# A change to a kernel

A Trainium2 kernel in raw Bass. Each change is traced through the code before it is run; then its result is given, and at the end why.

## The inputs

From the reference program:

~~~python
kernel_name = 'mk_gnn_ffn_d2_gnn_r16_ad7b88'
~~~

The reference program's inputs, by name, type and shape:

~~~text
x: float32 [6250, 256]
src: int32 [100000]
dst: int32 [100000]
edge_weight: float32 [100000]
L0_gnn_W: float32 [256, 256]
L0_gnn_bias: float32 [256]
L0_gnn_gamma: float32 [256]
L0_gnn_beta: float32 [256]
L0_ffn_attention_mask: float32 [8, 1, 1, 256]
L0_ffn_wr: float32 [256, 1]
L0_ffn_br: float32 [1]
L0_ffn_w1: float32 [256, 1024]
L0_ffn_b1: float32 [1024]
L0_ffn_w2: float32 [1024, 256]
L0_ffn_b2: float32 [256]
L1_gnn_W1: float32 [256, 256]
L1_gnn_b1: float32 [256]
L1_gnn_W2: float32 [256, 256]
L1_gnn_b2: float32 [256]
L1_gnn_eps: float32 [1]
L1_gnn_offset: float32 [256]
L1_gnn_scale: float32 [256]
L1_ffn_Wr: float32 [256, 8]
L1_ffn_br: float32 [8]
L1_ffn_ln_g: float32 [8, 256]
L1_ffn_ln_b: float32 [8, 256]
L1_ffn_W1: float32 [8, 256, 1024]
L1_ffn_b1: float32 [8, 1024]
L1_ffn_W2: float32 [8, 1024, 256]
L1_ffn_b2: float32 [8, 256]
~~~

## The kernel

This version passes the check below. Parts that the changes do not touch are left out, as marked.

~~~python
from contextlib import ExitStack, contextmanager
import concourse.bass as bass
from concourse import mybir
ALU = mybir.AluOpType
ACT = mybir.ActivationFunctionType
AX = mybir.AxisListType
F32 = mybir.dt.float32
I32 = mybir.dt.int32
U32 = mybir.dt.uint32
F32R = mybir.dt.float32r
BF16 = mybir.dt.bfloat16
P = 128
# ... lines 13 to 18 left out
EP = 125
EJ = E // EP
GC = 20
NG = EJ // GC
EG = 5
BLK = 6 * GC
NBLK = -(-EJ // BLK)
RUN = 8
TP, TB = 50, 25
RUNS_D = -(-(GC * EP + NT * (RUN - 1)) // (RUN * P))
SLOT_C = RUNS_D * RUN
BIG = 8192
CHUNKS = -(-(E + NT * (RUN - 1)) // P)
SLOTS = CHUNKS + NT - 1
TRASH = P * CHUNKS
RECORDS = TRASH + RUNS_D * P * RUN
# ... lines 35 to 43 left out
NE = 8
# ... lines 45 to 52 left out
assert EP * EJ == E and NG * GC == EJ and RUNS_D * RUN * P < BIG and CHUNKS % GSEM == 0 and SLOTS % GB == 0 and RING % GSEM == 0 and NT % GROUP == 0 and GROUPS % 2 == 1
LN_EPS = 1e-5
assert E + NT * (RUN - 1) <= NT * GB * P and CHUNKS <= NT * GB and NT - 1 < RING
assert STEPS - 1 >= NT and GB * (STEPS - 1) >= (GB + 1) * (NT - 1)
assert RUN == 8 and P == 128 and RUNS_D <= 4 and NG <= P and NG % EG == 0 and NT <= TP == 2 * TB and NBLK <= 7 and BLK <= P
# ... lines 58 to 75 left out
def build(nc, x, src, dst, edge_weight, g0_w, g0_bias, g0_gamma, g0_beta, f0_wr_in, f0_br, f0_w1, f0_b1_in, f0_w2, f0_b2_in,
          g1_w1, g1_b1, g1_w2, g1_b2, g1_eps, g1_offset, g1_scale, m_wr, m_br, m_g, m_b, m_w1, m_b1, m_w2, m_b2, out):
    dram = lambda name, shape, dt=F32: nc.dram_tensor(name, shape, dt, kind="Internal").ap()
# ... lines 79 to 89 left out
    with ctx:
        def sem(name):
            return ctx.enter_context(nc.semaphore(name))
        def sb(name, shape, dt=F32, at=None):
            return (at or ctx).enter_context(nc.sbuf_tensor(name, shape, dt))
        s = Steps(nc.vector, sem("vector_step"))
        dma_open = sem("indirect_dma_open")
        psum = ctx.enter_context(nc.psum_tensor("psum", [P, 8, BANK], F32))
        X = sb("X", [P, NT + 1, D])
        ident = sb("ident", [P, P])
        columns = sb("columns", [P, P])
        before = sb("before", [P, P])
# ... lines 102 to 146 left out
            steps(dve.tensor_tensor(spread, of[:, :, 1], of[:, :, 4], ALU.subtract))
            steps(dve.scalar_tensor_tensor(spread, spread, 0.25, spread, ALU.mult, ALU.mult))
            steps(dve.tensor_tensor(var, of[:, :, 2], of[:, :, 5], ALU.add))
            steps(dve.scalar_tensor_tensor(var, var, 1.0 / D, spread, ALU.mult, ALU.add))
        def row_moments(dve, steps):
            moments_of(dve, steps, slice(0, NT))
        var_ready, root_ready = sem("var_ready"), sem("root_ready")
        def row_rstd(dve, steps, eps, n):
            dve.tensor_scalar(rstd[:], moments[:, :, 1], eps, None, ALU.add).then_inc(var_ready, 1)
            dve.wait_ge(root_ready, n)
            steps(dve.reciprocal(rstd[:], rstd[:]))
        def row_root(act, n):
            act.wait_ge(var_ready, n)
            act.activation(rstd[:], rstd[:], ACT.Sqrt).then_inc(root_ready, 1)
        def normalise_tile(dve, to, rows, t):
            return dve.tensor_scalar(to, row(rows, t), moments[:, bass.ds(t, 1), 0], rstd[:, bass.ds(t, 1)],
                                     ALU.subtract, ALU.mult)
# ... lines 164 to 169 stand in the diff
            chunk_hot = at_early("chunk_hot", [P, 2, SLOTS], F32, 4 * SLOTS)
            rows = at_early("rows", [P, 7, 2 * P], F32, 6 * SLOTS)
            field_ints = at_early("field_ints", [P, 2, 4 * P], I32, 6 * SLOTS + 14 * P)
            src_i = here("src_i", [P, EJ], I32)
            dst_i = here("dst_i", [P, EJ], I32)
            fields = here("fields", [P, 2, EJ])
            code, w_e = fields[:, 0, :], fields[:, 1, :]
            tile_b = here("tile_b", [P, EJ], BF16)
            tile_i = code.bitcast(I32)
            hot = here("hot", [P, TP, EJ], BF16)
            in_group = here("in_group", [P, EJ])
            group_of = here("group_of", [P, NBLK, NG])
            earlier = here("earlier", [P, BLK])
            ranker, ranker_f = here("ranker", [P, P], BF16), here("ranker_f", [P, P])
            ones_b = here("ones_b", [P, 1], BF16)
            off_edges = here("off_edges", [P, 1])
            col_total = here("col_total", [P, NBLK, TP])
# ... lines 187 to 198 left out
            slot_columns = here("slot_columns", [P, 6, SLOT_COLUMNS])
            slot_rank, slot_tile_f, ring_no, slot_lo, slot_hi, slot_row = (slot_columns[:, f, :] for f in range(6))
            chunk_of_slot = here("chunk_of_slot", [P, SLOT_COLUMNS])
            slot_rows = here("slot_rows", [3 * SLOT_COLUMNS, P], I32)
            shift = here("shift", [P, NT + 1])
            edges = here("edges", [P, 2 * (NT + 1)])
            spread = here("spread", [P, EG, 2 * (NT + 1)])
            slot_no = here("slot_no", [P, SLOT_COLUMNS])
            run_no = here("run_no", [P, RUNS_D])
            over = here("over", [P, EJ])
            passed = over[:, 0:SLOT_COLUMNS * NT].rearrange("p (k t) -> p k t", t=NT)
            passed_of = over[:, SLOT_COLUMNS * NT:2 * SLOT_COLUMNS * NT].rearrange("p (k t) -> p k t", t=NT)
            ring_start = here("ring_start", [P, CHUNKS // RING])
            moved = here("moved", [P, EG, RUNS_D])
            place = here("place", [P, NG, RUNS_D], I32)
            slot_i, row_i, high_i, column_i = (here(w, [P, 2, GC], I32) for w in ("slot_i", "row_i", "high_i", "column_i"))
            to_row = here("to_row", [P, 2, GC, P])
# ... lines 216 to 222 stand in the diff
            minus_mean = here("minus_mean", [P, NT])
            small_i = value[:].rearrange("p u j f c -> p (u j f c)").bitcast(I32)[:, 0:2 * P + NBLK * NG]
            zero = to_row[:].rearrange("p u j q -> p (u j q)")
            words = 2 * RECORDS // P
            by_row = records.rearrange("(r f) -> r f", f=2)
            src_in, rest_in = sem("src_in"), sem("dst_and_weight_in")
            x_loaded = sem("x_loaded")
            pads_set = sem("pads_set")
            iota_done = sem("iota_done")
            zero_set = sem("zero_set")
            records_clear = sem("records_clear")
            consts_done, hot_done = sem("consts_done"), sem("hot_done")
            counts_made, counts_kept = sem("counts_made"), sem("counts_kept")
            COLUMN_TOTALS, SAME_GROUP, GROUP_TOTALS, SUMS_OVER_GROUPS, RANKED_TILES, FIRSTS, BASES = 1, 2, 3, 5, 7, 8, 9
            COLUMNS_KEPT, GROUPS_KEPT, RUNS_KNOWN = 1, 2, 3
            hi_kept, lo_kept, bases_moved = sem("base_hi_kept"), sem("base_lo_kept"), sem("bases_moved")
            map_ready, map_turned, map_kept = sem("map_ready"), sem("map_turned"), sem("map_kept")
            map_moved, map_in, bounds_spread = sem("map_moved"), sem("map_in"), sem("slot_bounds_spread")
            tiles_ordered = sem("tiles_ordered")
            RANKS_KNOWN, FIRSTS_KNOWN = 1, 2
            spread_ready, edges_spread, placed = sem("spread_ready"), sem("edges_spread"), sem("placed")
            ranked, slots_read = sem("ranked"), sem("slots_read")
            to_row_ready = sem("to_row_ready")
            permuted, across_kept, turned, rec_kept = (sem(w) for w in ("permuted", "across_kept", "records_turned", "rec_kept"))
# ... lines 247 to 253 stand in the diff
                return psum[0:TP, 4 + b // 4, b % 4 * BLK:b % 4 * BLK + columns_of(b)]
            def chunk_groups(k):
# ... lines 256 to 263 stand in the diff
                return range(first, min(NT, first + XN_PER)) if g >= XN_FROM else range(0)
            @block.sync
            def _(sp):
                sp.dma_start(src_i[0:EP, :], src.rearrange("(p j) -> p j", j=EJ)).then_inc(src_in, 16)
                sp.dma_start(dst_i[0:EP, :], dst.rearrange("(p j) -> p j", j=EJ)).then_inc(rest_in, 16)
                sp.dma_start(w_e[0:EP], edge_weight.rearrange("(p j) -> p j", j=EJ)).then_inc(rest_in, 16)
                sp.wait_ge(pads_set, 1)
                sp.dma_start(X[:, 0:NT - 1, :], by_node(x)).then_inc(x_loaded, 16)
                sp.dma_start(X[0:NLAST, NT - 1, :], x[(NT - 1) * P:N, :]).then_inc(x_loaded, 16)
                sp.wait_ge(zero_set, 1)
                sp.dma_start(records.rearrange("(q c) -> q c", q=P), zero[:, 0:words]).then_inc(records_clear, 16)
                sp.wait_ge(hi_kept, 2)
                sp.dma_start(hot[EP:EP + 1, :, :], base_hi[0:TP, :]).then_inc(bases_moved, 16)
                sp.wait_ge(lo_kept, 2)
                sp.dma_start(hot[EP + 1:EP + 2, :, :], base_lo[0:TP, :]).then_inc(bases_moved, 16)
                for t in range(NT):
                    sp.wait_ge(xn_ready, t + 1)
                    sp.dma_start(table[0][t * P:(t + 1) * P, :], xn[:, t % 4, :]).then_inc(stored[t % 4], 16)
                sp.wait_ge(map_kept, 1)
# ... lines 283 to 289 left out
                for u in range(2):
                    sp.wait_ge(scattered[u], 16 * RUNS_D * (NG // 2))
                for u in range(4):
                    sp.wait_ge(stored[u], 16 * (NT // 4 + (u < NT % 4)))
                sp.wait_ge(map_in, 64)
            @block.gpsimd
            def _(pool):
                pool.memset(zero, 0.0).then_inc(zero_set, 1)
                pool.iota(small_i[:, 0:P], [[1, P]], base=0, channel_multiplier=0).then_inc(iota_done, 1)
                pool.iota(small_i[:, P:P + 1], [[0, 1]], base=0, channel_multiplier=1).then_inc(iota_done, 1)
                pool.iota(small_i[:, P + 8:P + 8 + SLOT_COLUMNS], [[P, SLOT_COLUMNS]], base=0, channel_multiplier=1).then_inc(iota_done, 1)
                pool.iota(small_i[:, P + 16:P + 16 + RUNS_D], [[P, RUNS_D]], base=0, channel_multiplier=1).then_inc(iota_done, 1)
                pool.iota(small_i[:, 2 * P:2 * P + NBLK * NG], [[-BLK, NBLK], [GC, NG]], base=0, channel_multiplier=-1).then_inc(iota_done, 1)
                pool.iota(tile_i, [[-1, EJ]], base=0, channel_multiplier=GC).then_inc(iota_done, 1)
                pool.wait_ge(records_clear, 16)
                def scatter(g):
                    if g % EG == 0:
                        pool.wait_ge(placed, g // EG + 1)
                    pool.wait_ge(rec_kept, g + 1)
                    if g >= 1:
                        pool.wait_ge(scattered[(g - 1) % 2], 16 * RUNS_D * ((g - 1) // 2 + 1))
                    pool.sem_inc(dma_open, 1)
# ... lines 312 to 318 stand in the diff
            def _(dve):
                dve.memset(X[:, NT - 1:NT + 1, :], 0.0).then_inc(pads_set, 1)
                dve.wait_ge(iota_done, 6)
                s(dve.tensor_copy(columns[:], small_i[:, 0:P]))
                s(dve.tensor_copy(part[:], small_i[:, P:P + 1]))
                s(dve.memset(ones_b[:], 1.0))
                s(dve.memset(hot[0:EP, NT:TP, :], 0.0))
                s(dve.tensor_copy(slot_no[:], small_i[:, P + 8:P + 8 + SLOT_COLUMNS]))
                s(dve.tensor_copy(run_no[:], small_i[:, P + 16:P + 16 + RUNS_D]))
                s(dve.tensor_scalar(ident[:], columns[:], part[:, 0:1], None, ALU.is_equal))
                s(dve.tensor_scalar(before[:], columns[:], part[:, 0:1], None, ALU.is_gt))
                s(dve.memset(ones[:], 1.0))
                s(dve.tensor_scalar(last_nodes[:], part[:], float(NLAST), None, ALU.is_lt))
                group_v = group_of[:].rearrange("p b g -> p (b g)")
                s(dve.tensor_copy(group_v, small_i[:, 2 * P:2 * P + NBLK * NG]))
                s(dve.tensor_scalar(over[:, 0:NBLK * NG], group_v, float(1 - GC), None, ALU.is_ge))
                s(dve.scalar_tensor_tensor(group_v, group_v, 0.0, over[:, 0:NBLK * NG],
                                           ALU.is_le, ALU.mult))
                s(dve.tensor_copy(in_group[0:NG, :], tile_i[0:NG, :]))
                s(dve.tensor_scalar(over[0:NG, :], in_group[0:NG, :], float(1 - GC), None, ALU.is_ge))
# ... lines 339 to 341 left out
                s(dve.scalar_tensor_tensor(ranker_f[:], ident[:], float(BIG), before[:], ALU.mult, ALU.add))
                s(dve.tensor_scalar(off_edges[:], part[:], float(EP), None, ALU.is_ge))
# ... lines 344 to 351 left out
                s(dve.tensor_scalar(tile_i[0:EP, :], src_i[0:EP, :], 7, None, ALU.logical_shift_right))
                s(dve.tensor_copy(tile_b[0:EP, :], tile_i[0:EP, :]))
                for t in range(NT):
                    dve.tensor_scalar(hot[0:EP, t, :], tile_b[0:EP, :], float(t), None, ALU.is_equal).then_inc(hot_done, 1)
# ... lines 356 to 362 left out
                s(dve.tensor_scalar(src_i[0:EP, :], src_i[0:EP, :], P - 1, None, ALU.bitwise_and))
                s(dve.scalar_tensor_tensor(code[0:EP, :], dst_i[0:EP, :], float(P), src_i[0:EP, :], ALU.mult, ALU.add))
# ... lines 365 to 373 left out
                s(dve.tensor_scalar(padded_i[0:NG, :], total[0:NG, 0:NT], float(RUN - 1), None, ALU.add))
# ... lines 375 to 378 left out
                dve.tensor_scalar(run_slot[0:NG, 0:NT], first_run[0:NG, :], float(RUN), None, ALU.mult).then_inc(counts_kept, 1)
                dve.wait_ge(counts_kept, RUNS_KNOWN)
                dve.wait_ge(counts_made, SUMS_OVER_GROUPS)
                s(dve.tensor_scalar(tile_size_wide[0:NT, :], psum[0:NT, 3, 64:64 + P], float(RUN - 1), None, ALU.add))
                s(dve.scalar_tensor_tensor(size_order[0:NT, :], psum[0:NT, 3, 0:NT], 64.0, columns[0:NT, 0:NT], ALU.mult, ALU.add))
                s(dve.scalar_tensor_tensor(own_order[0:NT, :], psum[0:NT, 3, 64:65], 64.0, part[0:NT, :], ALU.mult, ALU.add))
                s(dve.tensor_scalar(smaller[0:NT, :], size_order[0:NT, :], own_order[0:NT, 0:1], 0.0, ALU.is_lt, ALU.add,
                                    accum_out=rank[0:NT, :]))
                dve.tensor_scalar(rank_hot[0:NT, :], columns[0:NT, 0:NT], rank[0:NT, 0:1], None, ALU.is_equal).then_inc(tiles_ordered, 1)
                dve.wait_ge(tiles_ordered, RANKS_KNOWN)
                dve.wait_ge(counts_made, RANKED_TILES)
                s(dve.tensor_copy(size_of_rank[:, 0:NT], psum[:, 3, 192:192 + NT]))
                s(dve.tensor_copy(rank_tile_f[:, 0:NT], psum[:, 3, 256:256 + NT]))
                s(dve.tensor_tensor_scan(end_of_rank[:, 0:NT], ones[:, 0:NT], size_of_rank[:, 0:NT], 0.0, ALU.mult, ALU.add))
                s(dve.tensor_tensor(first_of_rank[:, 0:NT], end_of_rank[:, 0:NT], size_of_rank[:, 0:NT], ALU.subtract))
                s(dve.scalar_tensor_tensor(smaller[0:NT, :], rank_hot[0:NT, :], 1.0, first_of_rank[0:NT, 0:NT], ALU.mult, ALU.mult,
                                           accum_out=tile_first[0:NT, :]))
                dve.tensor_scalar(first_wide[0:NT, :], ident[0:NT, 0:NT], tile_first[0:NT, 0:1], None, ALU.mult).then_inc(tiles_ordered, 1)
                dve.wait_ge(hi_kept, 2)
                dve.wait_ge(counts_made, BASES)
# ... lines 399 to 404 stand in the diff
                s(dve.tensor_tensor(edges[0:NG, NT + 2:2 * NT + 2], shift[0:NG, 1:NT + 1], shift[0:NG, 0:NT], ALU.subtract))
                def spread_edges(k):
                    n = chunk_groups(k)
                    dve.tensor_tensor(spread[0:NG, 0:n, :], edges[0:NG, :].unsqueeze(1).to_broadcast([NG, n, 2 * (NT + 1)]),
                                      ident[0:NG, EG * k:EG * k + n].unsqueeze(2).to_broadcast([NG, n, 2 * (NT + 1)]),
                                      ALU.mult).then_inc(spread_ready, 1)
                def place_runs(k):
                    n = chunk_groups(k)
                    dve.wait_ge(edges_spread, k + 1)
                    of = psum[:, 7, 0:n * 2 * (NT + 1)].rearrange("p (g e) -> p g e", g=n)
                    four = [P, n, RUNS_D, NT + 1]
                    reached = over[:, 0:n * RUNS_D * (NT + 1)].rearrange("p (g d t) -> p g d t", g=n, d=RUNS_D)
                    s(dve.tensor_tensor(reached, of[:, :, 0:NT + 1].unsqueeze(2).to_broadcast(four),
                                        run_no[:].unsqueeze(1).unsqueeze(3).to_broadcast(four), ALU.is_le))
                    s(dve.tensor_tensor(reached, reached, of[:, :, NT + 1:2 * (NT + 1)].unsqueeze(2).to_broadcast(four), ALU.mult))
                    s(dve.tensor_reduce(moved[:, 0:n, :], reached, AX.X, ALU.add))
                    dve.scalar_tensor_tensor(place[:, EG * k:EG * k + n, :], run_no[:].unsqueeze(1).to_broadcast([P, n, RUNS_D]), float(RUN),
# ... lines 422 to 425 left out
                def order_slots():
                    s(dve.tensor_copy(end_i[:], end_of_rank[:, 0:NT]))
                    s(dve.tensor_scalar(end_i[:], end_i[:], 7, None, ALU.logical_shift_right))
                    s(dve.tensor_tensor(last_slot[:], end_i[:], columns[:, 0:NT], ALU.add))
# ... lines 430 to 435 left out
                    s(dve.tensor_tensor(passed, slot_no[:].unsqueeze(2).to_broadcast(wide), last_slot[:].unsqueeze(1).to_broadcast(wide), ALU.is_gt))
                    s(dve.tensor_reduce(slot_rank, passed, AX.X, ALU.add))
                    for f in range(3):
                        s(dve.tensor_tensor(passed_of, passed, rise[:, f, :].unsqueeze(1).to_broadcast(wide), ALU.mult))
# ... lines 440 to 448 left out
                    s(dve.tensor_scalar(ring_start[:], columns[:, 1:1 + rings], float(RING), None, ALU.mult))
                    s(dve.tensor_tensor(past_ring, chunk_of_slot[:].unsqueeze(2).to_broadcast([P, SLOT_COLUMNS, rings]),
                                        ring_start[:].unsqueeze(1).to_broadcast([P, SLOT_COLUMNS, rings]), ALU.is_ge))
# ... lines 452 to 454 left out
                    for h in range(2):
# ... lines 456 to 458 left out
                        s(dve.tensor_scalar(in_slot[:, of], lo, part[:, 0:1], None, ALU.is_le))
                        s(dve.scalar_tensor_tensor(in_slot[:, of], hi, part[:, 0:1], in_slot[:, of], ALU.is_gt, ALU.mult))
                        s(dve.tensor_scalar(chunk_hot[:, 0, of], first, part[:, 0:1], None, ALU.is_equal))
                        s(dve.tensor_scalar(chunk_hot[:, 1, of], first, float(P), part[:, 0:1], ALU.add, ALU.is_equal))
                def read_slots(g):
                    u = g % 2
                    dve.wait_ge(ranked, g + 1)
                    dve.tensor_reduce(slot_i[0:EP, u, :], psum[0:EP, 2 * u:2 * u + 2, 0:GC * TB].rearrange("p b (j t) -> p j b t", t=TB),
                                      AX.XY, ALU.max).then_inc(slots_read, 1)
                for g in range(NG):
                    u = g % 2
                    if u == 0:
                        read_slots(g)
                        read_slots(g + 1)
                        dve.wait_ge(slots_read, g + 2)
                        dve.tensor_scalar(row_i[0:EP], slot_i[0:EP], 3, P - 1, ALU.logical_shift_right, ALU.bitwise_and)
                        s(dve.tensor_scalar(high_i[0:EP], slot_i[0:EP], 7, 3 * RUN, ALU.logical_shift_right, ALU.bitwise_and))
# ... lines 476 to 482 stand in the diff
                                      to_column[0:EP, u, :, :].unsqueeze(1).to_broadcast([EP, 2, GC, SLOT_C]),
                                      fields[0:EP, :, g * GC:(g + 1) * GC].unsqueeze(3).to_broadcast([EP, 2, GC, SLOT_C]), ALU.mult)
                    for q in range(ROW_PIECES):
# ... lines 486 to 492 stand in the diff
                        place_runs(g // EG + 1)
                    if g == NT // STATS_PER - 1:
                        row_moments(dve, s)
                        dve.tensor_scalar(rstd[:], moments[:, :, 1], 1e-5, None, ALU.add).then_inc(var_ready, 1)
                    if g == NT // STATS_PER + 1:
                        dve.wait_ge(root_ready, 1)
                        s(dve.reciprocal(rstd[:], rstd[:]))
                        dve.scalar_tensor_tensor(minus_mean[:], moments[:, :, 0], -1.0, rstd[:], ALU.mult, ALU.mult).then_inc(scale_ready, 1)
                order_slots()
            @block.scalar
            def _(act):
                act.wait_ge(counts_made, BASES)
                act.copy(base_hi[0:TP, 0:4 * BLK], psum[0:TP, 4, 0:4 * BLK]).then_inc(hi_kept, 1)
                act.copy(base_hi[0:TP, 4 * BLK:EJ], psum[0:TP, 5, 0:EJ - 4 * BLK]).then_inc(hi_kept, 1)
                for g in range(NG):
# ... lines 508 to 517 stand in the diff
                        act.wait_ge(scale_ready, 1)
                    for t in tiles_in(g):
                        if t >= 4:
                            act.wait_ge(stored[t % 4], 16 * (t // 4))
                        act.activation(xn[:, t % 4, :], row(X, t), ACT.Identity, bias=minus_mean[:, t:t + 1],
                                       scale=rstd[:, t:t + 1]).then_inc(xn_ready, 1)
                act.wait_ge(map_turned, 1)
                act.copy(slot_rows[:], psum[0:3 * SLOT_COLUMNS, 7, 0:P]).then_inc(map_kept, 1)
            @block.tensor
            def _(pe):
                for t in range(NT):
                    pe.wait_ge(hot_done, t + 1)
                    for b in range(NBLK):
                        ins = pe.matmul(psum[0:columns_of(b), 0, b * 64 + t:b * 64 + t + 1], hot[0:EP, t, b * BLK:b * BLK + columns_of(b)],
                                        ones_b[0:EP, :], start=True, stop=True)
                ins.then_inc(counts_made, 1)
                pe.wait_ge(consts_done, 1)
                pe.matmul(psum[0:BLK, 1, 0:BLK], in_group[0:NG, 0:BLK], in_group[0:NG, 0:BLK], start=True, stop=True).then_inc(counts_made, 1)
# ... lines 536 to 550 left out
                for b in range(NBLK):
                    n = columns_of(b)
                    pe.matmul(base_bank(b), col_total[0:n, b, :], earlier[0:n, 0:n], start=True, stop=False)
                    ins = pe.matmul(base_bank(b), run_slot[0:NG, :], in_group[0:NG, b * BLK:b * BLK + n], start=False, stop=True)
                ins.then_inc(counts_made, 1)
                def edges_of(k):
                    n = chunk_groups(k)
                    pe.wait_ge(spread_ready, k + 1)
                    if k >= 1:
                        pe.wait_ge(placed, k)
                    pe.matmul(psum[:, 7, 0:n * 2 * (NT + 1)], ones[0:NG, :], spread[0:NG, 0:n, :].rearrange("p g e -> p (g e)"),
                              start=True, stop=True).then_inc(edges_spread, 1)
                def rank(g):
                    if g >= 2:
                        pe.wait_ge(slots_read, g - 1)
                    for b in range(2):
                        ins = pe.matmul(psum[:, 2 * (g % 2) + b, 0:GC * TB].rearrange("p (j t) -> p t j", t=TB), ranker[0:EP + 2, :],
                                        hot[0:EP + 2, b * TB:(b + 1) * TB, g * GC:(g + 1) * GC], start=True, stop=True)
# ... lines 569 to 577 stand in the diff
                rank(1)
                for g in range(NG):
                    u = g % 2
                    if u == 0 and g + 2 < NG:
# ... lines 582 to 588 stand in the diff
                        ins = pe.matmul(sums_of(u), value[0:EP, u, j, :, :].rearrange("p f c -> p (f c)"), to_row[0:EP, u, j, :],
                                        start=j == 0, stop=j == GC - 1)
                    ins.then_inc(permuted, 1)
                    if g % EG == 0 and g // EG + 1 < NG // EG:
                        edges_of(g // EG + 1)
                    if g >= 1:
                        turn(g - 1)
                turn(NG - 1)
                pe.wait_ge(map_ready, 1)
                pe.transpose(psum[0:3 * SLOT_COLUMNS, 7, 0:P], slot_columns[:, 0:3, :].rearrange("p f k -> p (f k)"), ident[:]).then_inc(map_turned, 1)
# ... lines 599 to 604 stand in the diff
                                            ident[:, 0:n], start=True, stop=True)
                    ins.then_inc(bounds_spread, 1)
        A = sb("A", [P, 2 * UNITS, D], at=graph)
        complete = sb("complete", [1, STEPS], at=graph)
        finished = sb("finished", [1, STEPS + 1], at=graph)
        finish_tile = sb("finish_tile", [1, STEPS], I32, at=graph)
        def edge_fields(scope, name):
            return (sb(name + "source", [P, CHUNKS], I32, at=scope), sb(name + "local", [P, SLOTS], at=scope), sb(name + "weight", [P, SLOTS], at=scope))
        HB = HM // P
        norm_scope = ctx.enter_context(ExitStack())
        later_fields = -(-nc.sbuf_base // 32) * 32
        later_field = lambda name, columns, dt, before: nc.alloc_sbuf_tensor_at("e1_" + name, [P, columns], dt, offset=later_fields + 4 * before)
        later = (later_field("source", CHUNKS, I32, 0), later_field("local", SLOTS, F32, CHUNKS), later_field("weight", SLOTS, F32, CHUNKS + SLOTS))
        first_here = lambda what, shape, dt=F32: sb("f0_" + what, shape, dt, norm_scope)
        f0_first = first_here("w1", [P, KD * HB * P])
        f0_first_lo = nc.alloc_sbuf_tensor_at("f0_w1_lo", [P, KD * HB * P], F32R, offset=nc.sbuf_base - 4 * KD * HB * P)
        node_stats = sb("node_stats", [P, KD, NT + 1, 6], at=norm_scope)
        assert nc.sbuf_base >= later_fields + 4 * (CHUNKS + 2 * SLOTS)
# ... lines 623 to 628 left out
        class EdgeFields:
            def __init__(self, here):
                self.code_i, self.local_i = field_ints[:, 0, :], field_ints[:, 1, :]
                self.rows_in = [sem("rows_in0"), sem("rows_in1")]
                self.turned, self.slots_turned = sem("fields_turned"), sem("slots_turned")
# ... lines 634 to 649 left out
            def turn(self, pe):
                for b in range(7):
# ... lines 652 to 654 left out
                    ins = pe.transpose(psum[:, b // 4, b % 4 * P:b % 4 * P + n], rows[0:n, b, 0:2 * P:2], ident[0:n, 0:n])
                    if b in (3, 6):
                        ins.then_inc(self.turned, 1)
# ... lines 658 to 666 left out
            def make(self, dve):
                code_i, local_i = self.code_i, self.local_i
                for h, (start, end) in enumerate(self.halves(CHUNKS)):
                    dve.wait_ge(self.turned, h + 1)
# ... lines 671 to 687 left out
        class FinishedTile:
            def __init__(self, here, name):
                self.rows = here("rows", [P, D])
                self.staged, self.turned = sem(name + "staged"), sem(name + "tile_turned")
            def stage(self, act, k, t):
                wait(act, self.turned, k)
                act.copy(self.rows[:], row(A, t)).then_inc(self.staged, 1)
            def turn(self, pe, k, bank_free, times):
                wait(pe, bank_free, times)
                pe.wait_ge(self.staged, k + 1)
                for i in range(KD):
                    ins = pe.transpose(psum[:, 7, i * P:(i + 1) * P], self.rows[:, i * P:(i + 1) * P], ident[:])
                ins.then_inc(self.turned, 1)
        class NodeRows:
            def __init__(self, here):
# ... lines 703 to 706 left out
                self.xt_out, self.across, self.across_out = (sem("g0_" + w) for w in ("xt_out", "across", "across_out"))
# ... lines 708 to 712 left out
            def keep_turned(self, act, k):
                act.wait_ge(self.tile.turned, k + 1)
                act.copy(self.xt[:].rearrange("p k n -> p (k n)"), psum[:, 7, 0:D]).then_inc(self.xt_out, 1)
            def first_product(self, pe, k):
# ... lines 717 to 722 left out
                ins.then_inc(self.across, 1)
            def count(self, dve, k, t):
                dve.wait_ge(self.across, k + 1)
# ... lines 726 to 733 left out
            def keep_across(self, act, k, t):
                act.wait_ge(self.counted, k + 1)
                act.sem_inc(dma_open, 1)
                act.copy(row(A, t), psum[:, 7, D:2 * D]).then_inc(self.across_out, 1)
        class GraphTiles:
# ... lines 739 to 775 left out
            def keep_turned(self, act, k):
                act.wait_ge(self.tile.turned, k + 1)
                act.copy(self.xt[:].rearrange("p k n -> p (k n)"), psum[:, 7, 0:D]).then_inc(self.xt_out, 1)
# ... lines 779 to 854 left out
            def turn_normal(self, pe, k):
                pe.wait_ge(self.normal_ready, k + 1)
                wait(pe, self.normal_out, k)
                for i in range(KD):
                    ins = pe.transpose(psum[:, self.BANK_OF, i * P:(i + 1) * P], self.normal[:, i * P:(i + 1) * P], ident[:])
                ins.then_inc(self.normal_turned, 1)
            def keep_normal_turned(self, act, k):
                act.wait_ge(self.normal_turned, k + 1)
                wait(act, self.scored, k)
                act.copy(self.normal_t[:], psum[:, self.BANK_OF, 0:D]).then_inc(self.normal_out, 1)
# ... lines 865 to 885 left out
        def aggregate(rows, name, through_mlp, source, local, weight):
# ... lines 887 to 889 left out
            with ExitStack() as scope, nc.Block() as block:
                here = lambda what, shape, dt=F32: sb(name + what, shape, dt, scope)
# ... lines 892 to 951 left out
                def _(dve):
                    def make_routes(n, g):
                        for j in range(g * GSEM, (g + 1) * GSEM):
                            ins = dve.tensor_scalar(route[:, (n * GB + j) % (GB + GSEM), :], columns[:], local[:, n * GB + j:n * GB + j + 1],
                                                    weight[:, n * GB + j:n * GB + j + 1], ALU.is_equal, ALU.mult)
# ... lines 957 to 1012 left out
                def _(pe):
# ... lines 1014 to 1018 left out
                    for n in range(STEPS):
                        u = n % 2
                        for g in range(GROUPS_OF):
# ... lines 1022 to 1026 left out
                            _, at = nc.values_load_multi_w_load_instructions(
                                slot_ring[0:1, first:first + GSEM], engines=(mybir.EngineType.PE,), min_val=0, max_val=RING - 1,
                                skip_runtime_bounds_check_because="the ring's places are below its size")
                            for j in range(g * GSEM, (g + 1) * GSEM):
# ... lines 1031 to 1033 left out
                                ins = pe.matmul(sums_of(c), route[:, c % (GB + GSEM), :], row(got, at[j % GSEM]), start=True, stop=True)
# ... lines 1035 to 1114 left out
        assert f0_w1.shape[1] == HM
        token_scope = ctx.enter_context(ExitStack())
        with nc.Block() as block:
            here = lambda what, shape, dt=F32: sb("f0_" + what, shape, dt, token_scope)
# ... lines 1119 to 1147 left out
            normal, turned, kept = sem("ln1_normal"), sem("ln1_turned"), sem("ln1_kept")
# ... lines 1149 to 1170 left out
            class TopK:
                PRODUCTS = 12
                def __init__(self):
                    of = lambda what, shape, dt=F32: here("topk_" + what, shape, dt)
# ... lines 1175 to 1190 left out
                def search(self, dve, s):
# ... lines 1192 to 1203 left out
                    def find(keys, T, at):
                        wide = [P, DIGITS, NT]
                        for d in range(4):
                            unit = float(16 ** (3 - d))
                            s(dve.tensor_scalar(cand[:], columns[:, 1:1 + DIGITS], unit, T[:, 0:1], ALU.mult, ALU.add))
                            s(dve.tensor_tensor(self.reached[:], keys[:].unsqueeze(1).to_broadcast(wide),
                                                cand[:].unsqueeze(2).to_broadcast(wide), ALU.is_ge))
                            dve.tensor_reduce(hits[:], self.reached[:], AX.X, ALU.add).then_inc(counted, 1)
                            dve.wait_ge(counted_all, at + d + 1)
# ... lines 1213 to 1220 left out
                    s(dve.tensor_scalar(equal[:], hi[:], self.T_hi[:, 0:1], None, ALU.is_equal))
# ... lines 1222 to 1224 left out
                    s(dve.tensor_scalar(equal[:], lo[:], self.T_lo[:, 0:1], None, ALU.is_equal))
# ... lines 1226 to 1254 left out
            def _(pe):
                def turn_back(p):
                    pe.wait_ge(active, KD * (1 + -(-p // PER_STEP)))
                    wait(pe, summed, p - 1)
                    for j, t in enumerate(tiles_in(p)):
                        for k in range(KD):
                            ins = pe.transpose(psum[:, BACK[p % 2], j * D + k * P:j * D + (k + 1) * P], A[:, t, k * P:(k + 1) * P], ident[:])
                    ins.then_inc(back, 1)
                def turn(p):
                    pe.wait_ge(normal, tiles_in(p).stop)
                    wait(pe, kept, p)
                    for j in range(len(tiles_in(p))):
                        for k in range(KD):
                            ins = pe.transpose(psum[:, FORTH, j * D + k * P:j * D + (k + 1) * P], normal_of(p)[:, j, k * P:(k + 1) * P], ident[:])
                    ins.then_inc(turned, 1)
# ... lines 1270 to 1327 left out
            def _(act):
# ... lines 1329 to 1336 left out
                def keep_turned(p):
                    act.wait_ge(turned, p + 1)
                    act.copy(pair_of(A, p), psum[:, FORTH, 0:len(tiles_in(p)) * D].rearrange("p (j d) -> p j d", d=D)).then_inc(kept, 1)
                def round_x(m):
                    act.wait_ge(kept, m + 1)
                    wait(act, hid, HB * (m - 1))
                    act.copy(by_tile(xt_hi[:, m % 2, :, :]), unit_of(m)).then_inc(x_hi_ready, 1)
                def hidden(n, m):
                    wait(act, made, 2 * (m - 1))
                    for q in range(4):
# ... lines 1347 to 1354 left out
                        act.copy(ht_hi[:, m % 2, of], ht[:, of]).then_inc(h_hi, 1)
# ... lines 1356 to 1365 left out
                def keep_made(m):
                    act.wait_ge(x_ready, m + 1)
                    for j in range(2):
                        scale_rows(m, j)
                        act.wait_ge(made, 2 * m + (j + 1))
                        act.copy(A[:, 2 * m + j, :], psum[:, MADE + j, 0:D]).then_inc(made_out, 1)
                        for i in turns_behind(m, j):
                            keep_turned(i)
                act.copy(w1_hi[:], w1[:]).then_inc(high, 1)
# ... lines 1375 to 1384 left out
                act.copy(w2_hi[:], w2[:]).then_inc(high, 1)
                act.copy(b2_hi[:], b2[:]).then_inc(high, 1)
                act.copy(ones_r[:], ones[0:2, :]).then_inc(high, 1)
# ... lines 1388 to 1413 left out
            def _(dve):
# ... lines 1415 to 1456 left out
                def normalise(p):
                    wait(dve, turned, p - 1)
# ... lines 1459 to 1522 left out
        sb("later_fields", [P, -(-(later_fields - nc.sbuf_base) // 4) + CHUNKS + 2 * SLOTS], at=field_scope)
# ... lines 1524 to 1530 left out
        with ExitStack() as scope, nc.Block() as block:
            here = lambda what, shape, dt=F32: sb("e_" + what, shape, dt, scope)
            def loaded_and_low(what, shape):
                loaded = here(what, shape)
                offset = nc.sbuf_base - 4 * shape[1] * shape[2]
                return loaded, nc.alloc_sbuf_tensor_at("e_" + what + "_lo", shape, F32R, offset=offset)
# ... lines 1537 to 1551 left out
            def early(what, shape, dt=F32):
                size = 2 if dt is BF16 else 4
                for n in shape[1:]:
                    size *= n
                at, routing_at[0] = routing_at[0], routing_at[0] + (size + 31) // 32 * 32
                assert routing_at[0] <= inner_end
                return nc.alloc_sbuf_tensor_at("r_" + what, shape, dt, offset=at)
            C = 2 * NT
# ... lines 1560 to 1568 left out
            at = early("at", [P, C, NE])
# ... lines 1570 to 1588 left out
            turned, x_ready = sem("e_turned"), sem("e_x_ready")
# ... lines 1590 to 1595 left out
            def rounds(engine, start, work, loop=None):
                def at(n, u, left):
# ... lines 1598 to 1603 left out
                for n in range(start, 2):
                    work(at(n, n % 2, 4))
                with (loop or engine.Fori)(1, pairs + (PEELED - 2)) as i:
                    for u in range(2):
                        work(at(2 * i + u, u, 4))
                for r in range(4):
                    work(at(2 * pairs + (2 * PEELED - 4 + r), r % 2, 4 - r))
# ... lines 1611 to 1645 left out
            def _(pool):
# ... lines 1647 to 1671 left out
                pool.tensor_copy(columns_b[:], columns[:]).then_inc(prepared, 1)
# ... lines 1673 to 1679 left out
                wide = lambda of: of[:].unsqueeze(2).to_broadcast([P, NT, NE])
# ... lines 1681 to 1691 left out
            def _(pe):
                def work(part):
                    if part(2):
# ... lines 1695 to 1697 left out
                        for k in range(KD):
                            for j in range(2):
                                ins = pe.transpose(psum[:, 7 * u, k * MT + j * P:k * MT + (j + 1) * P],
                                                   rows[:, u, j, k * P:(k + 1) * P], ident[:])
                        ins.then_inc(turned, 1)
# ... lines 1703 to 1737 left out
                pe.matmul(psum[0:1, 7, 0:P], exp_f[:], ident[:], start=True, stop=True).then_inc(ranked, 1)
# ... lines 1739 to 1754 left out
            def _(dve):
# ... lines 1756 to 1758 left out
                def work(part):
# ... lines 1760 to 1773 left out
                    if part(2):
# ... lines 1775 to 1778 left out
                        dve.wait_ge(turned, m + 1)
                        wait(dve, hid, HB * (m - 1))
                        wait(dve, x_ready, m)
                        dve.tensor_copy(share_of[:, bass.ds(2 * m, 2)].unsqueeze(2), rows[:, u, :, D:D + NE][:, :, one])
# ... lines 1783 to 1802 left out
                numbers = columns[:, 0:NE].unsqueeze(1).to_broadcast([P, NT, NE])
                wide = lambda a: a.unsqueeze(2).to_broadcast([P, NT, NE])
                s(dve.tensor_tensor(logit[:], scores[:, 0:NT, :], router_bias[:].unsqueeze(1).to_broadcast([P, NT, NE]), ALU.add))
                def best(k, scores):
                    s(dve.tensor_reduce(top[:, :, k], scores[:], AX.X, ALU.max))
                    s(dve.tensor_tensor(picked[:], scores[:], wide(top[:, :, k]), ALU.is_equal))
                    s(dve.scalar_tensor_tensor(picked[:], picked[:], -float(NE), numbers, ALU.mult, ALU.add))
                    s(dve.tensor_reduce(pick[:], picked[:], AX.X, ALU.min))
                    s(dve.tensor_scalar(pick[:], pick[:], float(NE), None, ALU.add))
                    s(dve.tensor_tensor(hot[:, :, k, :], numbers, wide(pick[:]), ALU.is_equal))
# ... lines 1813 to 1836 left out
                for h in range(2):
                    s(dve.tensor_tensor(at[:, h * NT:(h + 1) * NT, :], psum[:, 1 + h, 0:NT * NE].rearrange("p (c e) -> p c e", e=NE),
                                        upto[:, :, h * NT:(h + 1) * NT].rearrange("p e c -> p c e"), ALU.add))
                s(dve.tensor_tensor(at[:], at[:], hot[:].rearrange("p t k e -> p (t k) e"), ALU.mult))
                s(dve.tensor_reduce(slot_f[:], at[:], AX.X, ALU.add))
# ... lines 1842 to 1844 left out
                def high_hots(g, u):
                    for c in range(2 * GROUP):
                        ins = dve.tensor_scalar(is_hi[:, u, c, :], columns_b[:, 0:SC], slot_hi[:, bass.ds(g * (2 * GROUP) + c, 1)], None, ALU.is_equal)
                    ins.then_inc(is_hi_ready, 1)
                def hots(g, u, again):
# ... lines 1850 to 1852 left out
                    for c in range(2 * GROUP):
                        ins = dve.tensor_scalar(is_lo[:, u, c, :], columns_b[:], slot_lo[:, bass.ds(g * (2 * GROUP) + c, 1)], None, ALU.is_equal)
# ... lines 1855 to 1873 left out
                for j in range(2):
                    half = lambda of: of.rearrange("p (c j) -> p c j", j=2)[:, :, j]
                    s(dve.tensor_scalar(half(pad[:]), half(psum[:, 5, 0:SC]), 0.0, past_end[:, j:j + 1], ALU.is_equal, ALU.mult))
# ... lines 1877 to 1881 left out
            def _(act):
# ... lines 1883 to 1886 left out
                def work(part):
                    if part(1):
# ... lines 1889 to 1891 left out
                        for q in range(4):
# ... lines 1893 to 1899 left out
                            act.copy(ht_hi[:, u, of], ht[:, of]).then_inc(h_hi, 1)
                    if part(2):
# ... lines 1902 to 1904 left out
                        act.copy(w1_hi[:, u, :], w1[:, u, :]).then_inc(w1_hi_ready, 1)
# ... lines 1906 to 1908 left out
                    if part(1):
# ... lines 1910 to 1912 left out
                        act.copy(w2_hi[:, u, :], w2[:, u, :]).then_inc(w2_hi_ready, 1)
# ... lines 1914 to 1930 left out
def kernel(x, src, dst, edge_weight, L0_gnn_W, L0_gnn_bias, L0_gnn_gamma, L0_gnn_beta, L0_ffn_attention_mask, L0_ffn_wr,
# ... lines 1932 to 1939 left out
    def weight_blocks(a):
        a = np.asarray(a)
        return a.reshape(NE, -1, P, a.shape[2]).transpose(0, 2, 1, 3)
# ... lines 1943 to 1954 left out
    args = {name: nc.dram_tensor("in_" + name, a.shape, mybir.dt.from_np(a.dtype), kind="ExternalInput").ap()
# ... lines 1956 to 1960 left out
~~~

## The check

Each version is built for the chip and then run in the instruction-level simulator with its race detector on. The run must end, and the outputs must be finite and agree with the reference within bounds. A version can fail by a data race, a semaphore race, a deadlock, NaN or inf, wrong values, a read of memory that it has not written, or a refusal by the build. The simulator fills memory that was never written with NaN and refuses most reads of bytes that still belong to an earlier tile.

## Change 1, to the kernel above

~~~diff
--- before.py
+++ after.py
@@ -164,6 +164,7 @@
         graph = ctx.enter_context(ExitStack())
         with ExitStack() as scope, nc.Block() as block:
             here = lambda name, shape, dt=F32: sb(name, shape, dt, scope)
+            ROW_PIECES, RECS, STATS_PER, XN_FROM, XN_PER = 4, 4, 7, 9, 2
             early = -(-(nc.sbuf_base + 18 * 4 * D) // 32) * 32
             at_early = lambda name, shape, dt, before: nc.alloc_sbuf_tensor_at(name, shape, dt, offset=early + 4 * before)
             in_slot = at_early("in_slot", [P, SLOTS], F32, 3 * SLOTS)
@@ -216,7 +217,8 @@
             to_column = here("to_column", [P, 2, GC, SLOT_C], BF16)
             value = here("value", [P, 2, GC, 2, SLOT_C])
             across = here("across", [2 * SLOT_C, 2, P])
-            rec = here("rec", [P, 2, RUNS_D, RUN, 2])
+            rec = here("rec", [P, RECS, RUNS_D, RUN, 2])
+            numbers = psum[:, 4, 0:P]
             xn = here("xn", [P, 4, D])
             tile_size_wide, tile_wide = xn[:, 0, 0:P], xn[:, 0, P:2 * P]
             size_order, rank_hot, smaller, first_wide = (xn[:, 1, 64 * i:64 * i + NT] for i in range(4))
@@ -247,7 +249,6 @@
             scattered = [sem("scattered0"), sem("scattered1")]
             scale_ready, xn_ready = sem("x_scale_ready"), sem("xn_ready")
             stored = [sem(f"xn_stored{u}") for u in range(4)]
-            ROW_PIECES, STATS_PER, XN_FROM, XN_PER = 4, 7, 9, 2
             def columns_of(b):
                 return min(BLK, EJ - b * BLK)
             def base_bank(b):
@@ -256,8 +257,10 @@
                 return min(EG, NG - EG * k)
             def sums_of(u):
                 return psum[0:2 * SLOT_C, 5 + u, 0:P]
+            def turned_of(u):
+                return psum[:, 5 + u, P:P + 2 * SLOT_C]
             def bounds_of(f, h):
-                bank, at = (((0, 0), (1, 0)), ((2, 0), (3, 0)), ((5, 0), (6, 0)))[f][h]
+                bank, at = (((0, 0), (1, 0)), ((2, 0), (3, 0)), ((4, 0), (7, P)))[f][h]
                 return psum[:, bank, at:at + min(BANK, SLOTS - h * BANK)]
             def tiles_in(g):
                 first = max(0, g - XN_FROM) * XN_PER
@@ -312,7 +315,7 @@
                     for d in range(RUNS_D):
                         pool.indirect_dma_start(
                             by_row, bass.IndirectOffsetOnAxis(ap=place[:, g, d:d + 1].bitcast(U32), axis=0),
-                            rec[:, g % 2, d, :, :].rearrange("p i f -> p (i f)"), None).then_inc(scattered[g % 2], 16)
+                            rec[:, g % RECS, d, :, :].rearrange("p i f -> p (i f)"), None).then_inc(scattered[g % 2], 16)
                 for g in range(NG):
                     scatter(g)
             @block.vector
@@ -399,6 +402,8 @@
                 for bank, n in ((4, 4 * BLK), (5, EJ - 4 * BLK)):
                     at = slice((bank - 4) * 4 * BLK, (bank - 4) * 4 * BLK + n)
                     dve.tensor_tensor(base_lo[0:TP, at], psum[0:TP, bank, 0:n], base_hi[0:TP, at], ALU.subtract).then_inc(lo_kept, 1)
+                dve.wait_ge(lo_kept, 2)
+                s(dve.tensor_copy(numbers, columns[:]))
                 s(dve.tensor_tensor(shift[0:NG, 0:NT], psum[0:NG, 2, 64:64 + NT], run_slot[0:NG, 0:NT], ALU.subtract))
                 s(dve.tensor_copy(edges[0:NG, 1:NT + 1], upto_run[0:NG, :]))
                 s(dve.tensor_copy(edges[0:NG, NT + 1:NT + 2], shift[0:NG, 0:1]))
@@ -476,7 +481,7 @@
                         s(dve.scalar_tensor_tensor(column_i[0:EP], slot_i[0:EP], RUN - 1, high_i[0:EP], ALU.bitwise_and, ALU.bitwise_or))
                         s(dve.tensor_tensor(to_column[0:EP].rearrange("p u j c -> p (u j) c"),
                                             column_i[0:EP].rearrange("p u j -> p (u j)").unsqueeze(2).to_broadcast([EP, 2 * GC, SLOT_C]),
-                                            columns[0:EP, 0:SLOT_C].unsqueeze(1).to_broadcast([EP, 2 * GC, SLOT_C]), ALU.is_equal))
+                                            numbers[0:EP, 0:SLOT_C].unsqueeze(1).to_broadcast([EP, 2 * GC, SLOT_C]), ALU.is_equal))
                     if g >= 2:
                         dve.wait_ge(permuted, g - 1)
                     dve.tensor_tensor(value[0:EP, u, :, :, :].rearrange("p j f c -> p f j c"),
@@ -486,7 +491,7 @@
                         of = slice(q * GC // ROW_PIECES, (q + 1) * GC // ROW_PIECES)
                         shape = [EP, GC // ROW_PIECES, P]
                         dve.tensor_tensor(to_row[0:EP, u, of, :], row_i[0:EP, u, of].unsqueeze(2).to_broadcast(shape),
-                                          columns[0:EP, :].unsqueeze(1).to_broadcast(shape), ALU.is_equal).then_inc(to_row_ready, 1)
+                                          numbers[0:EP].unsqueeze(1).to_broadcast(shape), ALU.is_equal).then_inc(to_row_ready, 1)
                     if g % EG == 0 and g // EG + 1 < NG // EG:
                         spread_edges(g // EG + 1)
                     if g % EG == 2 and g // EG + 1 < NG // EG:
@@ -508,10 +513,10 @@
                     act.wait_ge(permuted, g + 1)
                     act.copy(across[:, g % 2, :], sums_of(g % 2)).then_inc(across_kept, 1)
                     act.wait_ge(turned, g + 1)
-                    if g >= 2:
-                        act.wait_ge(scattered[g % 2], 16 * RUNS_D * (g // 2))
-                    act.copy(rec[:, g % 2, :, :, :].rearrange("p d i f -> p f (d i)"),
-                             psum[:, 4, 0:2 * SLOT_C].rearrange("p (f c) -> p f c", f=2)).then_inc(rec_kept, 1)
+                    if g >= RECS:
+                        act.wait_ge(scattered[g % 2], 16 * RUNS_D * ((g - RECS) // 2 + 1))
+                    act.copy(rec[:, g % RECS, :, :, :].rearrange("p d i f -> p f (d i)"),
+                             turned_of(g % 2).rearrange("p (f c) -> p f c", f=2)).then_inc(rec_kept, 1)
                     if g == NT // STATS_PER - 1:
                         row_root(act, 1)
                     if g == XN_FROM:
@@ -569,9 +574,7 @@
                     ins.then_inc(ranked, 1)
                 def turn(g):
                     pe.wait_ge(across_kept, g + 1)
-                    if g >= 1:
-                        pe.wait_ge(rec_kept, g)
-                    pe.transpose(psum[:, 4, 0:2 * SLOT_C], across[:, g % 2, :], ident[0:2 * SLOT_C, 0:2 * SLOT_C]).then_inc(turned, 1)
+                    pe.transpose(turned_of(g % 2), across[:, g % 2, :], ident[0:2 * SLOT_C, 0:2 * SLOT_C]).then_inc(turned, 1)
                 edges_of(0)
                 pe.wait_ge(bases_moved, 32)
                 rank(0)
@@ -582,7 +585,7 @@
                         rank(g + 2)
                         rank(g + 3)
                     if g >= 2:
-                        pe.wait_ge(across_kept, g - 1)
+                        pe.wait_ge(rec_kept, g - 1)
                     for j in range(GC):
                         if j % (GC // ROW_PIECES) == 0:
                             pe.wait_ge(to_row_ready, ROW_PIECES * g + j * ROW_PIECES // GC + 1)
@@ -599,6 +602,8 @@
                 for h in range(2):
                     for f in range(3):
                         to = bounds_of(f, h)
+                        if (f, h) == (2, 1):
+                            pe.wait_ge(map_kept, 1)
                         for k in range(4 * h, min(SLOT_COLUMNS, 4 * h + 4)):
                             n = min(P, SLOTS - k * P)
                             ins = pe.matmul(to[:, (k - 4 * h) * P:(k - 4 * h) * P + n], slot_columns[:, 3 + f, k:k + 1].to_broadcast([P, P]),
~~~

### Trace

1. The hunks in order.
 - The constants move to the top of the block, and `RECS = 4` joins them.
 - `rec` goes from 2 to `RECS` slots. `numbers` names PSUM bank 4, columns 0:128.
 - The old constants line goes.
 - `turned_of(u)` names bank 5+u, columns P:P+2*SLOT_C. The third field of `bounds_of` moves from banks 5 and 6 to bank 4 and to bank 7 from column 128.
 - The scatter reads `rec[:, g % RECS, ...]`.
 - Vector waits `lo_kept` 2 and copies `columns` into `numbers`.
 - `to_column` and `to_row` compare with `numbers`.
 - ACT waits for the scatter of g-4 instead of g-2, and reads `turned_of`.
 - `turn` loses its `rec_kept` wait and writes `turned_of`.
 - The sums of g wait on `rec_kept` g-1 instead of `across_kept` g-1.
 - PE waits `map_kept` before bounds (2, 1).

2. Names. `rec` and `tiles_in` come after the moved constants. The other `numbers = columns[:, 0:NE]...` is local to a later Vector function. `numbers` is an AP with two dims, so `numbers[0:EP]` followed by `.unsqueeze(1)` gives [EP, 1, P], which broadcasts to [EP, 5, 128].

3. Sizes. The asserts (`NBLK <= 7`, `NG % EG == 0`) give at most EJ = 800, NG = 40, E = 100000. With NT at most 50, CHUNKS is at most 784 and SLOTS at most 833. RUNS_D = ceil((2500 + 7 NT)/1024) = 3, hence SLOT_C = 24 and 2*SLOT_C = 48. `rec` grows by 2*3*8*2*4 = 384 bytes per partition; the full total cannot be formed from the printed lines. The early buffers have fixed offsets from the scope's base and `rec` is allocated late, so only `xn` and `minus_mean` shift.

4. Does the new bounds place fit a bank? At h = 1 the width is at most 833 - 512 = 321, so columns 128 to 449 of bank 7, inside 512. The matmuls use k = 4, 5, 6 with n = 128, 128 and at most 65 (SLOT_COLUMNS is 7). Each stays in one bank.

5. Is `numbers` written over live data? Bank 4 holds the bases. PE finished them before `counts_made` BASES; ACT's reads end with `hi_kept` 2, which Vector waits on; Vector's own reads end with `lo_kept` 2, newly waited on just before the copy. The copy is fp32 into PSUM, which Vector may write, and `s(...)` wraps it as the other ordered steps are. The first reads, at g = 0, come after it under the same name.

6. Are the new operands legal? `to_row` reads `row_i` from SBUF and `numbers` from PSUM; `to_column` does likewise with `column_i`. The Trainium skill's PSUM page allows one tensor input from PSUM per Vector instruction, and each has one. Reads there may have any element-aligned dtype.

7. Does another engine touch bank 4 during those reads? `turn` has left it. Rank uses banks 0 to 3, sums and turns 5 and 6, edges 7. The next writer is bounds (2, 0) on PE. PE has by then passed `to_row_ready` up to 4*NG, incremented by the reading instructions themselves, and then `map_ready`. The last `to_column` read, at g = NG-2, feeds `to_row` later on Vector under `s` steps. No later Vector code printed reads `numbers`; `order_slots` uses `columns`.

8. The sharing of banks 5 and 6, first trips. PE g=0: sums(0) in bank 5, `permuted` 1. ACT copies it, `across_kept` 1. PE g=1: sums(1) in bank 6, `permuted` 2, then turn(0) after `across_kept` 1 into bank 5, columns 128:176. ACT is waiting for `turned` 1, so nobody reads bank 5. ACT reads turned(0), `rec_kept` 1, then copies sums(1) from bank 6. PE g=2 waits `rec_kept` 1 before sums(2) in bank 5. Can that meet ACT's read of turned(0)? The wait closes it.

9. Same question for the middle, g=10. PE waits `rec_kept` 9, so records 0..8 have been read; bank 5 is free of record 8. It writes sums(10), then turn(9) into bank 6 after `across_kept` 10. The previous turn in bank 6 was turn(7), read before `rec_kept` 8, already passed. ACT can then only wait for `turned` 10 before reading bank 6, and it next reads bank 5 for sums(10) while PE must wait `rec_kept` 10 to write bank 6. The last turn, turn(39), goes to bank 6; its predecessor turn(37) was covered by `rec_kept` 38 at g=39, and `across_kept` 40 covers sums(39). No pair shares a bank at once.

10. The removed waits. The `across_kept` g-1 wait before sums(g) was already made by turn(g-2) in iteration g-1. The `rec_kept` wait in `turn` is replaced by the one ahead of sums. Flags: a `transpose` or a `start` clears the bits of its bank on the quadrants it writes; at turn(g-1) no sums group is open in that bank, since the group open last, sums(g), is in the other bank and has stopped. The data of `turned_of` is not cleared by a later `start`, and it has been read anyway.

11. Deadlock? Sums(g+1) need rec(g-1), which needs turn(g-1), issued by PE in iteration g, which needs across(g-1), already possible after sums(g-1). For g >= 4, rec(g) needs scatter(g-4), which needs rec(g-4) and `placed`, both earlier. The chain has no cycle.

12. The scatter wait. g=4: 16*3*(0//2+1) = 48 on `scattered[0]`, met by scatter 0. g=5: 48 on `scattered[1]`, scatter 1. g=39: (35//2+1) = 18, scatter 35 being the eighteenth odd one. Could increments of g-2 fill the count early? The pool issues g-2 only after g-3 completed, and g-3 only after g-4 completed, through `scattered[(g - 1) % 2]`. The full amount from g-4 therefore exists before any from g-2. The reused slot g % 4 last belonged to g-4.

13. Bank 7 at the end. PE transposes the map into columns 0:128, ACT copies it and increments `map_kept`; PE waits `map_kept` 1 before bounds (2, 1). ACT needs only `map_turned`, so no cycle. At h=0 PE writes banks 0, 2, 4; at h=1 banks 1, 3, 7 while Vector may read h=0. The Vector wait on `bounds_spread` lies in left-out lines; the sets of banks for the two halves remain disjoint.

14. Weighing: the riskiest new access is the turned record sharing a bank with the sums; `pe.wait_ge(rec_kept, g - 1)` closes it. What remains open is the total of SBUF, which grows by 384 bytes, and left-out lines. The forecast is a pass.

Verdict before the run: it passes the check (chance of passing: 89 in 100).

### Result

The version passed the check. It also gave the right result on a Trainium2 chip.

## Why change 1 passed

A near version failed with a data race:

~~~text
RaceCondition: Single-core race (core 0)
WRITE(psum) without proper synchronization with prior op READ(psum) which is DVE instruction #151, but this WRITE is only synchronized with DVE instructions through #150.
Prior Instruction I-890 : DVE TensorTensor wait:S[counts_made]>=9 out=[dt.bfloat16@dst_i_set:[[1600, 50], [1, 480]]] in=[dt.float32@psum_set+2048:[[4096, 50], [1, 480]], dt.bfloat16@src_i_set:[[1600, 50], [1, 480]]] op=AluOpType.subtract  update:S[base_lo_kept]++1
Current Instruction I-892 : DVE TensorCopy out=[dt.float32@psum_set+2048:[[4096, 128], [1, 128]]] in=[dt.float32@columns_set:[[128, 128], [1, 128]]]  update:S[vector_step]++1
~~~

From that version to this one:

~~~diff
--- before.py
+++ after.py
@@ -403,4 +403,5 @@
                     at = slice((bank - 4) * 4 * BLK, (bank - 4) * 4 * BLK + n)
                     dve.tensor_tensor(base_lo[0:TP, at], psum[0:TP, bank, 0:n], base_hi[0:TP, at], ALU.subtract).then_inc(lo_kept, 1)
+                dve.wait_ge(lo_kept, 2)
                 s(dve.tensor_copy(numbers, columns[:]))
                 s(dve.tensor_tensor(shift[0:NG, 0:NT], psum[0:NG, 2, 64:64 + NT], run_slot[0:NG, 0:NT], ALU.subtract))
~~~

The copy `s(dve.tensor_copy(numbers, columns[:]))` overwrites PSUM bank 4, columns 0:128, where the bases lay. The last bank 4 reader before it on the same engine is the first trip of the loop that subtracts `base_hi` from the bases and ends in `.then_inc(lo_kept, 1)`. Only `dve.wait_ge(lo_kept, 2)` orders the copy behind that read.

The near version lacks exactly this line. Its message names the pair: I-890 reads `psum_set+2048`, 50 partitions by 480 columns, and increments `base_lo_kept`; I-892 writes 128 by 128 words from the same offset. At 512 words a bank, 2048 is the start of bank 4. The message says the write was synchronised only through DVE #150, while the read is #151, so program order on the Vector queue did not count.

The deciding rule, that a write following a read on the same Vector queue still needs more than program order, comes from the message. The Trainium skill's Vector page measures a same-engine read after a write going stale, the opposite order; whether the near version would go wrong on a chip is not shown. ACT's reads of the bases are closed by `dve.wait_ge(hi_kept, 2)`. In the kernel before the change Vector wrote nothing into bank 4 here.

The trace in hindsight. The forecast was right, and step 5 decided it: it asked whether `numbers` lands on live data and named the new wait on `lo_kept` 2 as closing Vector's own reads. The final weighing called the shared sums banks the riskiest access; the near run shows a failure at step 5's place instead.

Step 7 is false in one phrase: the last `to_column` read "feeds `to_row`". The code builds `to_row` from `row_i` and `numbers`; `to_column` feeds `value`. Its conclusion stands, since `to_column` is made inside `s(...)` ahead of the `to_row` instructions.

Steps 3 and 13 left the SBUF total and the `bounds_spread` wait to unprinted lines; the build and the clean run settle both for this version.

To carry over. When a change writes new contents over PSUM words that the same Vector queue has just read, look for a wait that covers those reads or an explicit drain, because the race detector does not take queue order in place of one.
